# A change to a kernel

A Trainium2 kernel in raw Bass. Each change is traced through the code before it is run; then its result is given, and at the end why.

## The inputs

The reference program's inputs, by name, type and shape:

~~~text
x: float32 [8, 128, 128]
ctx_1024: float32 [8, 128, 128]
L0_attn_in_proj_w: float32 [512, 128]
L0_attn_conv_w: float32 [256, 1, 4]
L0_attn_conv_bias: float32 [256]
L0_attn_x_proj_w: float32 [40, 256]
L0_attn_dt_proj_w: float32 [256, 8]
L0_attn_dt_proj_bias: float32 [256]
L0_attn_A_log: float32 [256, 16]
L0_attn_D_skip: float32 [256]
L0_attn_convb_w: float32 [256, 1, 4]
L0_attn_convb_bias: float32 [256]
L0_attn_x_proj_b_w: float32 [40, 256]
L0_attn_dt_proj_b_w: float32 [256, 8]
L0_attn_dt_proj_b_bias: float32 [256]
L0_attn_A_b_log: float32 [256, 16]
L0_attn_D_b_skip: float32 [256]
L0_attn_out_proj_w: float32 [128, 256]
L0_xattn_Wq: float32 [128, 128]
L0_xattn_Wk: float32 [128, 128]
L0_xattn_Wv: float32 [128, 128]
L0_xattn_Wo: float32 [128, 128]
L0_ffn_gate_w: float32 [128, 8]
L0_ffn_w1: float32 [8, 128, 512]
L0_ffn_w2: float32 [8, 512, 128]
~~~

## The kernel

This version passes the check below. Parts that the changes do not touch are left out, as marked.

~~~python
from contextlib import ExitStack
import concourse.bass as bass
from concourse import mybir
F32 = mybir.dt.float32
BF16 = mybir.dt.bfloat16
U32 = mybir.dt.uint32
ALU = mybir.AluOpType
ACT = mybir.ActivationFunctionType
AX = mybir.AxisListType
P = 128
BANK = 512
EPS = 1e-5
def decoder_layer_kernel(nc, x, ctx_1024, in_proj_w, conv_w, conv_bias, x_proj_w, dt_proj_w, dt_proj_bias,
                         A_log, D_skip, convb_w, convb_bias, x_proj_b_w, dt_proj_b_w, dt_proj_b_bias,
                         A_b_log, D_b_skip, out_proj_w, Wq, Wk, Wv, Wo, gate_w, w1, w2, out):
    B, S, D = x.shape
    T = B * S
    TH = T // 2
    HB = B // 2
    DI = in_proj_w.shape[0] // 2
    NH = DI // P
    N = A_log.shape[1]
    R = dt_proj_w.shape[1]
    K = conv_w.shape[2]
    PAD = K - 1
    SP = S + 2 * PAD
    B3, C0, DT0 = 3 * N, 64, 96
    XM = DT0 + R
    VB = 6
    HEADS = 16
    DH = D // HEADS
    GH = 4
    CH = 8
    LAST = 2 * B + 6
    ROUTE0 = 2 * B + 3
    E = gate_w.shape[1]
    F = w1.shape[2]
    FC = F // P
    CAP = 160
    HC = CAP // 2
    SLOTS = E * CAP
    ST = SLOTS // P
    SCALE = float(DH) ** -0.5
    assert S == P and D == P and TH == BANK and NH == 2 and CH * S == 2 * BANK
    d_slots = nc.dram_tensor("dispatched_tokens", (SLOTS + T, D), F32).ap()
    d_expert = nc.dram_tensor("expert_outputs", (SLOTS + P, D), F32).ap()
    with ExitStack() as ctx:
        def sb(name, shape, dt=F32):
            return ctx.enter_context(nc.sbuf_tensor(name, shape, dt))
        def sem(name):
            return ctx.enter_context(nc.semaphore(name))
        bank = ctx.enter_context(nc.psum_tensor("bank", [P, 8, BANK], F32))
        ident = sb("ident", [P, P])
        x_tok = sb("x_tok", [P, B, D])
        ctx_tok = sb("ctx_tok", [P, B, D])
        b_row = sb("b_row", [P, 2, T])
        early = b_row[:, :, :].rearrange("p a t -> p (a t)")
        win = early[:, 0:512].rearrange("p (c d) -> p c d", c=2 * NH)
        wqkvo = early[:, 512:1024].rearrange("p (n d) -> p n d", n=4)
        wout = early[:, 1024:1280]
        xproj = early[0:R + 2 * N, 1280:1792].rearrange("p (a d) -> p a d", a=2)
        cw = sb("cw", [P, 2, NH, K])
        a_log = sb("a_log", [P, 2, NH, N])
        a_neg = sb("a_neg", [P, 2, NH, N])
        vec_rows = sb("vec_rows", [6 * NH, P])
        vec_cols = sb("vec_cols", [P, 6 * NH])
        dtw = sb("dtw", [P, 2, NH, XM])
        gate = sb("gate", [P, E])
        w1_sb = sb("w1_sb", [P, E, F])
        w2_sb = sb("w2_sb", [P, E, FC, D])
        xT = sb("xT", [P, B, SP])
        wkT = sb("wkT", [P, 2, K, P])
        winT = sb("winT", [P, 2 * NH, P])
        woutT = sb("woutT", [P, NH, D])
        xprojT = sb("xprojT", [P, 2, NH, XM])
        dtT = sb("dtT", [P, 2, NH, P])
        qkvT = sb("qkvT", [P, 3, D])
        woT = sb("woT", [P, HEADS // GH, D])
        diag_d = sb("diag_d", [P, 2, NH, P])
        sel = sb("sel", [B3, N, P], BF16)
        uT = sb("uT", [P, 2, NH, T])
        szT = sb("szT", [P, NH, T])
        sel_id = sb("sel_id", [B3, N])
        parts = sb("parts", [B3, 2, T], BF16)
        rows = sb("rows", [P, T])
        c_col = sb("c_col", [P, 2, B, N])
        acc = sb("acc", [P, VB, DI])
        y_part = wkT[:, :, :, :].rearrange("p a k d -> p a (k d)")
        soft_t = sb("soft_t", [P, T])
        delta = sb("delta", [P, 2, NH, T])
        du = uT
        arena = sb("arena", [P, 12, T])
        head_mask = sb("head_mask", [P, GH])
        group_mask = sb("group_mask", [P, HEADS // GH])
        k_maskT = sb("k_maskT", [P, B, GH, S])
        k_flat = k_maskT[:, :, :, :].rearrange("p b j k -> p (b j k)")
        v_pad = delta[:, :, :, :].rearrange("p a h t -> p (a h t)").rearrange("p (b h e) -> p b h e", b=B, h=HEADS)
        x1 = x_tok
        x2 = ctx_tok
        stats = sb("stats", [P, B, 6])
        moments = sb("moments", [P, B, 2])
        rstd = sb("rstd", [P, B])
        neg_half = sb("neg_half", [P, B])
        soft_buf = k_flat.rearrange("p (c t) -> p c t", t=T)
        soft = [[(soft_buf[:, 2 * h, :], soft_buf[:, 2 * h + 1, :], arena[:, 8 + h, :]) for h in range(NH)],
                [(soft_buf[:, 2 * h, :], soft_buf[:, 2 * h + 1, :], soft_buf[:, 2 * h, :]) for h in range(NH)]]
        soft_rest = [[soft_t[:, :], arena[:, 10, :]], [soft_t[:, :], soft_t[:, :]]]
        rmax = sb("rmax", [P, 2, CH])
        rsum = sb("rsum", [P, 3, CH])
        route = sb("route", [P, 3, B, E])
        route_b = sb("route_b", [P, 8, B])
        zeros = sb("zeros", [P, D])
        tri = sb("tri", [P, P], BF16)
        ones = sb("ones", [P, P], BF16)
        route_mask_bf = sb("route_mask_bf", [P, B, E], BF16)
        rev_e = sb("rev_e", [P, B, E])
        dump = sb("dump", [P, B])
        slot_u = sb("slot_u", [P, B], U32)
        take_u = sb("take_u", [P, B], U32)
        wk = arena[:, 8, :].rearrange("p (a k d) -> p a k d", a=2, k=K)
        u_pre = delta[:, 1, :, :]
        xi = k_flat[:, 0:B * SP].rearrange("p (b s) -> p b s", b=B)
        ctxT = arena[:, 10, :]
        dA = [[arena[:, 2 * (g % 2) + h, :] for h in range(NH)] for g in range(2)]
        dBx = [[arena[:, 4 + 2 * (g % 2) + h, :] for h in range(NH)] for g in range(2)]
        hs = [[arena[:, 8 + 2 * (g % 2) + h, :] for h in range(NH)] for g in range(2)]
        wo_pad = arena[:, 11, 0:BANK].rearrange("p (h e) -> p h e", h=HEADS)
        rests = soft_t[0:2 * N, :]
        y_rest = arena[:, 0, 0:BANK]
        yzT = uT[:, 0, :, :]
        res1 = arena[:, 8, :].rearrange("p (b d) -> p b d", b=B)
        x1T = arena[:, 9, :]
        q_maskT = uT[:, :, :, :].rearrange("p a h t -> p (a h) t")
        prob = [arena[:, c, :].rearrange("p (h k) -> p h k", h=CH) for c in range(3)]
        probT = [arena[:, 3 + c, :].rearrange("p (h k) -> p h k", h=CH) for c in range(2)]
        outT = [arena[:, 6, BANK * c:BANK * c + BANK] for c in range(2)]
        res2 = arena[:, 8, :].rearrange("p (b d) -> p b d", b=B)
        x2T = arena[:, 9, :]
        xe = arena[:, 0:2, :].rearrange("p a t -> p (a t)")[:, 0:SLOTS].rearrange("p (j d) -> p j d", j=ST)
        xeT = arena[:, 2:4, :].rearrange("p a t -> p (a t)")[:, 0:SLOTS]
        eoT = [arena[:, 9, CAP * k:CAP * k + CAP] for k in range(2)]
        hid = [arena[:, 4 + e, 0:FC * CAP].rearrange("p (c s) -> p c s", c=FC) for e in range(2)]
        eo = arena[:, 6:8, :].rearrange("p a (e s d) -> p (a e) s d", s=2, d=D)
        back = arena[:, 10, :].rearrange("p (b d) -> p b d", b=B)
        res3 = arena[:, 8, :].rearrange("p (b d) -> p b d", b=B)
        y_out = arena[:, 11, :].rearrange("p (b d) -> p b d", b=B)
        mamba_in = [(conv_w, conv_bias, x_proj_w, dt_proj_w, dt_proj_bias, A_log, D_skip),
                    (convb_w, convb_bias, x_proj_b_w, dt_proj_b_w, dt_proj_b_bias, A_b_log, D_b_skip)]
        def col(vec, h):
            return vec_cols[:, NH * vec + h:NH * vec + h + 1]
        x_in, win_in, small_in, wout_in = sem("x_in"), sem("win_in"), sem("small_in"), sem("wout_in")
        conv_w_in, small_gp_in = sem("conv_w_in"), sem("small_gp_in")
        ctx_in, attn_w_in, moe_w_in = sem("ctx_in"), sem("attn_w_in"), sem("moe_w_in")
        full = [sem(f"bank{i}_full") for i in range(8)]
        read = [sem(f"bank{i}_read") for i in range(8)]
        dve, act, pool = sem("dve_steps"), sem("act_steps"), sem("pool_steps")
        ident_ok, consts_ok, dtw_ok, pads_ok = sem("ident_ok"), sem("consts_ok"), sem("dtw_ok"), sem("pads_ok")
        wk_ok, diag_ok, sel_ok, head_mask_ok = sem("wk_ok"), sem("diag_ok"), sem("sel_ok"), sem("head_mask_ok")
        dt_rows_ok, parts_ok, a_exp, a_ok = sem("dt_rows_ok"), sem("parts_ok"), sem("a_exp"), sem("a_ok")
        rest_added, sel_id_ok = sem("rest_added"), sem("sel_id_ok")
        xpad_ok, conv_ok, silu_ok, e_used = sem("xproj_pad_ok"), sem("conv_ok"), sem("silu_ok"), sem("e_used")
        soft_in, delta_ok, du_ok = sem("softplus_terms"), sem("delta_ok"), sem("du_ok")
        b_bc, b_sb = sem("b_broadcast"), sem("b_in_sbuf")
        u_used = sem("u_used")
        dA_ok, dBx_ok, scanned = sem("dA_ok"), sem("dBx_ok"), sem("scanned")
        turned, acc_ok, part_ok, added = sem("turned"), sem("acc_ok"), sem("y_part_ok"), sem("added")
        var_ok, rstd_ok, x1_ok, x2_ok = sem("var_ok"), sem("rstd_ok"), sem("x1_ok"), sem("x2_ok")
        q_first_ok = sem("q_first_ok")
        exp_ok, sums_ok, prob_ok = sem("exp_ok"), sem("sums_ok"), sem("prob_ok")
        av_half = sem("av_half")
        wo_pad_ok, v_zero = sem("wo_pad_ok"), sem("v_zero")
        gate_d, gate_exp, route_mask = sem("gate_shifted"), sem("gate_exp"), sem("route_mask")
        slots_ok, zero_ok, dispatched = sem("slots_ok"), sem("zero_ok"), sem("dispatched")
        xe_in = [sem(f"xe_in{k}") for k in range(2)]
        take_ok, eo_out, y_ok, stored = sem("take_ok"), sem("eo_out"), sem("y_ok"), sem("stored")
        gathered = [sem(f"gathered_pair{k}") for k in range(B // 2)]
        plan = [("xT0", 0), ("xT1", 1), ("winT", 2), ("wkT0", 3)]
        plan += [("xi0", 0), ("xi1", 1), ("xproj", 6), ("u0_0", 4), ("u0_1", 5), ("dtw", 7), ("wkT1", 0), ("woutT", 1)]
        plan += [("x0_0", 2), ("x0_1", 3), ("qkv", 6), ("z00", 0), ("z01", 1), ("z10", 7), ("z11", 4), ("woT", 5)]
        plan += [("c0", 4)]
        plan += [(f"d0{h}{th}", 2 * h + th) for h in range(NH) for th in range(2)]
        plan += [("skip0_0", 7), ("skip0_1", 4), ("skip0_2", 5), ("y_rest", 6), ("u1_0", 2), ("u1_1", 3)]
        scan_from = len(plan)
        plan += [("x1_0", 7), ("x1_1", 7)]
        plan += [(f"d1{h}{th}", 7) for h in range(NH) for th in range(2)]
        plan += [("c1", 7), ("skip1_0", 7), ("skip1_1", 7), ("skip1_2", 7)]
        plan += [(f"yT{h}{th}", 2 * th + h) for th in range(2) for h in range(NH)]
        plan += [("ctxT0", 6), ("ctxT1", 7)]
        plan += [("o0", 4), ("o1", 5), ("k0", 0), ("v0", 1), ("k1", 2), ("v1", 3)]
        plan += [("x1T0", 6), ("q0", 4), ("x1T1", 7), ("s0", 0, 2), ("q1", 7), ("s1", 2, 2)]
        for i in range(LAST):
            if 1 <= i < 2 * B - 1:
                plan += [(f"s{i + 1}", 2 * ((i + 1) % 2), 2)]
            if 2 <= i < 2 * B + 2:
                plan += [(f"pT{i - 2}", 4, 2)]
            if i % 2 == 0 and 4 <= i < 2 * B + 4:
                plan += [(f"av{i // 2 - 2}", 6)]
            if i % 2 == 1 and 5 <= i < 2 * B + 5:
                plan += [(f"wo{i // 2 - 2}", 7)]
            if i == ROUTE0:
                plan += [("x2T0", 0), ("logits0", 1)]
        plan += [("count0", 2), ("x2T1", 3), ("logits1", 4), ("count1", 5)]
        plan += [("xeT0", 0), ("xeT1", 1), ("xeT2", 2)]
        for e in range(E + 2):
            plan += [(f"h{e}", 2 * (e % 2), 2)] if e < E else []
            plan += [(f"eoT{e - 1}", 4 + (e - 1) % 2)] if 1 <= e <= E else []
            plan += [(f"eo{e - 2}", 6 + e % 2)] if e >= 2 else []
        where, before, holder, uses = {}, {}, [None] * 8, [0] * 8
        for n, (name, i, *width) in enumerate(plan):
            if n == scan_from:
                held_at_scan, holder = holder[0:6], [None] * 6 + holder[6:8]
            banks = range(i, i + (width or [1])[0])
            where[name] = (i, uses[i])
            before[name] = sorted({holder[k] for k in banks} - {None})
            uses[i] += 1
            for k in banks:
                holder[k] = name
        def wait_read(eng, name):
            i, n = where[name]
            eng.wait_ge(read[i], n + 1)
        def to_fill(pe, name):
            for old in before[name]:
                wait_read(pe, old)
            return bank[:, where[name][0], :]
        def filled(name, last):
            last.then_inc(full[where[name][0]], 1)
        def to_read(eng, name):
            i, n = where[name]
            eng.wait_ge(full[i], n + 1)
            return bank[:, i, :]
        def was_read(name, last):
            last.then_inc(read[where[name][0]], 1)
        ROWS_AT, C_AT, D_AT, SKIP_AT = (1, 2), 9, (5, 6, 7, 8), (10, 12, 14)
        EXP_AT, REST_AT, ADD_AT, LN_AT, DELTA_AT, DU_AT = (7, 9), (8, 9), (9, 11), 11, (11, 13), 13
        def half(th):
            return slice(TH * th, TH * th + TH)
        def group(g):
            return slice(HB * g, HB * g + HB)
        def tiles(ap, n):
            return ap.rearrange("p (a c) -> p a c", a=n)
        def split_rests(eng, link, dr, th):
            cols = half(th)
            link(eng.tensor_copy(parts[0:2 * N, dr, cols], rests[:, cols]))
            link(eng.tensor_tensor(rests[0:N, cols], rests[0:N, cols], parts[0:N, dr, cols], ALU.subtract))
            eng.tensor_copy(parts[0:N, dr, cols], rests[0:N, cols]).then_inc(parts_ok, 1)
        def weigh_u(eng, dr, h):
            eng.wait_ge(delta_ok, NH * dr + h + 1)
            eng.wait_ge(u_used, dr + 1)
            eng.tensor_tensor(du[:, dr, h, :], delta[:, dr, h, :], uT[:, dr, h, :], ALU.mult).then_inc(du_ok, 1)
        block = ctx.enter_context(nc.Block())
        @block.sync
        def _(sp):
            sp.dma_start(x_tok[:, :, :], x.rearrange("b s d -> s b d")).then_inc(x_in, 16)
            sp.dma_start(win, in_proj_w.rearrange("(c p) d -> p c d", p=P)).then_inc(win_in, 16)
            for dr in range(2):
                sp.dma_start(cw[:, dr, :, :],
                             mamba_in[dr][0].rearrange("(h p) a k -> p h (a k)", p=P)).then_inc(conv_w_in, 16)
            for dr in range(2):
                _, cb, xp, _, dtb, _, dsk = mamba_in[dr]
                for v, vec in ((dr, cb), (2 + dr, dtb), (4 + dr, dsk)):
                    sp.dma_start(vec_rows[NH * v:NH * v + NH, :],
                                 vec.rearrange("(h p) -> h p", p=P)).then_inc(small_in, 16)
                sp.dma_start(xproj[:, dr, :], xp).then_inc(small_in, 16)
            sp.dma_start(wout, out_proj_w).then_inc(wout_in, 16)
            for n, w in enumerate((Wq, Wk, Wv, Wo)):
                sp.dma_start(wqkvo[:, n, :], w).then_inc(attn_w_in, 16)
            sp.dma_start(ctx_tok[:, :, :], ctx_1024.rearrange("b s d -> s b d")).then_inc(ctx_in, 16)
            sp.dma_start(gate[:, :], gate_w).then_inc(moe_w_in, 16)
            sp.dma_start(w1_sb[:, :, :], w1.rearrange("e d f -> d e f")).then_inc(moe_w_in, 16)
            sp.dma_start(w2_sb[:, :, :, :], w2.rearrange("e (c p) d -> p e c d", p=P)).then_inc(moe_w_in, 16)
            sp.wait_ge(consts_ok, 1)
            sp.dma_start(d_slots[0:SLOTS, :].rearrange("(j p) d -> p j d", p=P),
                         zeros[:, :].unsqueeze(1).to_broadcast([P, ST, D])).then_inc(zero_ok, 16)
            sp.dma_start(d_expert[SLOTS:SLOTS + P, :], zeros[:, :]).then_inc(zero_ok, 16)
            sp.wait_ge(dispatched, 16 * B)
            d_xe = d_slots[0:SLOTS, :].rearrange("(j p) d -> p j d", p=P)
            sp.dma_start(xe[:, 0:4, :], d_xe[:, 0:4, :]).then_inc(xe_in[0], 16)
            sp.dma_start(xe[:, 4:ST, :], d_xe[:, 4:ST, :]).then_inc(xe_in[1], 16)
            d_eo = d_expert[0:SLOTS, :].rearrange("(e s p) d -> p e s d", e=E, s=2)
            for e in range(0, E, 2):
                wait_read(sp, f"eo{e}")
                wait_read(sp, f"eo{e + 1}")
                sp.dma_start(d_eo[:, e:e + 2, :, :], eo[0:HC, e:e + 2, :, :]).then_inc(eo_out, 16)
            for g in range(2):
                sp.wait_ge(y_ok, HB * (g + 1))
                sp.dma_start(out[HB * g:HB * g + HB].rearrange("b s d -> s b d"),
                             y_out[:, group(g), :]).then_inc(stored, 16)
            sp.wait_ge(stored, 32)
        @block.gpsimd
        def _(gp):
            steps = [0]
            def link(ins):
                steps[0] += 1
                ins.then_inc(pool, 1)
                gp.wait_ge(pool, steps[0])
            link(gp.memset(ident[:, :], 0.0))
            gp.affine_select(out=ident[:, :], in_=ident[:, :], compare_op=ALU.not_equal, fill=1.0, base=0,
                             pattern=[[-1, P]], channel_multiplier=1).then_inc(ident_ok, 1)
            for dr in range(2):
                gp.dma_start(dtw[:, dr, :, DT0:XM],
                             mamba_in[dr][3].rearrange("(h p) r -> p h r", p=P)).then_inc(small_gp_in, 16)
                gp.dma_start(a_log[:, dr, :, :],
                             mamba_in[dr][5].rearrange("(h p) n -> p h n", p=P)).then_inc(small_gp_in, 16)
            gp.memset(xT[:, :, 0:PAD], 0.0).then_inc(pads_ok, 1)
            gp.memset(xT[:, :, PAD + S:SP], 0.0).then_inc(pads_ok, 1)
            gp.memset(dtw[:, :, :, 0:DT0], 0.0).then_inc(dtw_ok, 1)
            gp.memset(xi[:, :, 0:PAD], 0.0).then_inc(pads_ok, 1)
            gp.memset(xi[:, :, PAD + S:SP], 0.0).then_inc(pads_ok, 1)
            gp.memset(xprojT[:, :, :, :], 0.0).then_inc(xpad_ok, 1)
            link(gp.memset(wo_pad, 0.0))
            gp.wait_ge(attn_w_in, 64)
            gp.tensor_copy(wo_pad[:, :, 0:DH], wqkvo[:, 3, :].rearrange("p (h e) -> p h e", h=HEADS)).then_inc(wo_pad_ok, 1)
            gp.memset(zeros[:, :], 0.0).then_inc(consts_ok, 1)
            gp.memset(neg_half[:, :], -0.5).then_inc(consts_ok, 1)
            gp.memset(ones[:, :], 1.0).then_inc(consts_ok, 1)
            link(gp.memset(tri[:, :], 1.0))
            gp.affine_select(out=tri[:, :], in_=tri[:, :], compare_op=ALU.is_ge, fill=0.0, base=0,
                             pattern=[[1, P]], channel_multiplier=-1).then_inc(consts_ok, 1)
            gp.iota(rev_e[:, :, :], pattern=[[0, B], [-1, E]], base=E, channel_multiplier=0,
                    allow_small_or_imprecise_dtypes=True).then_inc(consts_ok, 1)
            gp.iota(dump[:, :], pattern=[[S, B]], base=SLOTS, channel_multiplier=1,
                    allow_small_or_imprecise_dtypes=True).then_inc(consts_ok, 1)
            wait_read(gp, "xproj")
            for dr in range(2):
                for h in range(NH):
                    last = gp.tensor_scalar(diag_d[:, dr, h, :], ident[:, :], col(4 + dr, h), None, ALU.mult)
            last.then_inc(diag_ok, 1)
            gp.wait_ge(sel_id_ok, 1)
            gp.tensor_copy(sel[:, :, :], sel_id[:, :].unsqueeze(2).to_broadcast([B3, N, P])).then_inc(sel_ok, 1)
            for th in range(2):
                wait_read(gp, f"x0_{th}")
                split_rests(gp, link, 0, th)
            def add_rest(dr, h):
                gp.wait_ge(e_used, NH * dr + h + 1)
                relu = soft[dr][h][1]
                if dr == 0:
                    for th in range(2):
                        wait_read(gp, f"d0{h}{th}")
                gp.tensor_tensor(relu, relu, soft_rest[dr][h], ALU.add).then_inc(rest_added, 1)
            add_rest(0, 0)
            def dbx_step(g, slot, dr, restarts=False):
                gp.wait_ge(b_sb, g + 1)
                for h in range(NH):
                    if isinstance(g, int) and g == 0:
                        gp.wait_ge(du_ok, h + 1)
                    if not isinstance(g, int) or g >= 2:
                        gp.wait_ge(scanned, NH * (g - 2) + h + 1)
                    if restarts:
                        edge = (S - 1) * dr
                        link(gp.memset(tiles(dA[slot][h], B)[:, :, edge:edge + 1], 0.0))
                    gp.tensor_tensor(dBx[slot][h], du[:, dr, h, :], b_row[:, slot, :], ALU.mult).then_inc(dBx_ok, 1)
            for g in range(N):
                dbx_step(g, g % 2, 0, restarts=g < 2)
                if g in ADD_AT:
                    h = ADD_AT.index(g)
                    add_rest(1, h)
                if g == DU_AT:
                    weigh_u(gp, 1, 0)
            gp.wait_ge(du_ok, 2 * NH)
            for j in range(2):
                dbx_step(N + j, j, 1, restarts=True)
            with gp.Fori(1, N // 2, 1) as i:
                for j in range(2):
                    dbx_step(N + 2 * i + j, j, 1)
            def rstd_of(norm, g):
                gp.wait_ge(var_ok, B * norm + HB * g + HB)
                link(gp.tensor_scalar(rstd[:, group(g)], moments[:, group(g), 1], EPS, None, ALU.add))
                gp.tensor_tensor(rstd[:, group(g)], rstd[:, group(g)], neg_half[:, group(g)],
                                 ALU.pow).then_inc(rstd_ok, 1)
            def rstds(norm):
                for g in range(2):
                    rstd_of(norm, g)
            gp.wait_ge(dA_ok, NH * 2 * N)
            gp.memset(v_pad[:, :, :, DH:32], 0.0).then_inc(v_zero, 1)
            rstds(0)
            for i in range(2 * B):
                gp.wait_ge(sums_ok, i + 1)
                gp.tensor_tensor(prob[i % 3], prob[i % 3], rsum[:, i % 3, :].unsqueeze(2).to_broadcast([P, CH, S]),
                                 ALU.mult).then_inc(prob_ok, 1)
            rstds(1)
            gp.wait_ge(zero_ok, 32)
            for g in range(2):
                gp.wait_ge(slots_ok, g + 1)
                for b in range(HB * g, HB * g + HB):
                    gp.indirect_dma_start(d_slots, bass.IndirectOffsetOnAxis(slot_u[:, b:b + 1], 0),
                                          x2[:, b, :], None).then_inc(dispatched, 16)
            gp.wait_ge(take_ok, 2)
            gp.wait_ge(eo_out, 16 * (E // 2))
            for b in range(B):
                gp.indirect_dma_start(back[:, b, :], None, d_expert,
                                      bass.IndirectOffsetOnAxis(take_u[:, b:b + 1], 0)).then_inc(gathered[b // 2], 16)
            rstds(2)
        @block.scalar
        def _(sc):
            def evacuate(name, dst, rearranged=lambda ap: ap, func=ACT.Copy, **how):
                was_read(name, sc.activation(dst, rearranged(to_read(sc, name)), func, **how))
            evacuate("xT1", xT[:, group(1), PAD:PAD + S], lambda ap: tiles(ap, HB))
            evacuate("winT", winT[:, :, :], lambda ap: tiles(ap, 2 * NH))
            evacuate("wkT0", wkT[:, 0, :, :], lambda ap: tiles(ap, K))
            for th in range(2):
                evacuate(f"xi{th}", xi[:, group(th), PAD:PAD + S], lambda ap: tiles(ap, HB))
            def silu_u(dr):
                for th in range(2):
                    evacuate(f"u{dr}_{th}", uT[:, dr, 0, half(th)], func=ACT.Silu, bias=col(dr, 0))
                sc.wait_ge(conv_ok, dr + 1)
                sc.activation(uT[:, dr, 1, :], u_pre[:, dr, :], ACT.Silu, bias=col(dr, 1)).then_inc(silu_ok, 1)
            wait_read(sc, "xproj")
            silu_u(0)
            evacuate("dtw", dtT[DT0:XM, :, :, :].rearrange("p a h e -> p (a h) e"),
                     lambda ap: tiles(ap, 2 * NH)[DT0:XM, :, :])
            def copy_rows(dr, th):
                sc.activation(rows[C0:XM, half(th)], to_read(sc, f"x{dr}_{th}")[C0:XM, :],
                              ACT.Copy).then_inc(dt_rows_ok, 1)
            def copy_c(dr):
                evacuate(f"c{dr}", c_col[:, dr, :, :], lambda ap: tiles(ap[:, 0:B * N], B))
            def absolute(dr, h, th):
                sc.activation(soft[dr][h][0][:, half(th)], to_read(sc, f"d{dr}{h}{th}"), ACT.Abs,
                              bias=col(2 + dr, h)).then_inc(act, 1)
            def exp_abs(dr, h):
                e = soft[dr][h][0]
                sc.wait_ge(act, 2 * NH * dr + 2 * h + 2)
                sc.activation(e, e, ACT.Exp, scale=-1.0).then_inc(soft_in, 1)
            def log_one_plus(dr, h):
                e, _, ln = soft[dr][h]
                sc.wait_ge(soft_in, 2 * NH * dr + NH)
                if dr:
                    sc.wait_ge(e_used, NH * dr + h + 1)
                sc.activation(ln, e, ACT.Ln, bias=1.0).then_inc(soft_in, 1)
            for th in range(2):
                copy_rows(0, th)
            evacuate("qkv", qkvT[:, :, :], lambda ap: tiles(ap[:, 0:3 * D], 3))
            for h in range(NH):
                for th in range(2):
                    evacuate(f"z{h}{th}", szT[:, h, half(th)], func=ACT.Silu)
            evacuate("woT", woT[:, :, :], lambda ap: tiles(ap, HEADS // GH))
            copy_c(0)
            sc.wait_ge(conv_ok, 2)
            for h in range(NH):
                for th in range(2):
                    absolute(0, h, th)
            sc.wait_ge(small_gp_in, 16 * 4)
            sc.activation(a_neg[:, :, :, :], a_log[:, :, :, :], ACT.Exp).then_inc(a_exp, 1)
            for h in range(NH):
                exp_abs(0, h)
            for h in range(NH):
                log_one_plus(0, h)
            def y_parts(g, n, slot, dr):
                sc.wait_ge(turned, 4 * g + 4)
                if not isinstance(g, int) or g >= 2:
                    sc.wait_ge(added, g - 1)
                for b in range(VB, B):
                    at = DI * (b - VB)
                    last = sc.activation(y_part[:, slot, at:at + DI], bank[:, 5, at:at + DI], ACT.Copy,
                                         scale=c_col[:, dr, b, bass.ds(n, 1)])
                last.then_inc(part_ok, 1)
            def copy_b(g, slot):
                sc.wait_ge(b_bc, g + 1)
                if not isinstance(g, int) or g >= 2:
                    sc.wait_ge(dBx_ok, NH * (g - 1))
                sc.activation(b_row[:, slot, :], bank[:, 0:2, :].rearrange("p a t -> p (a t)"),
                              ACT.Copy).then_inc(b_sb, 1)
            def scan_step(g, n, slot, dr, ahead=True):
                inner = slice(1 - dr, S - dr)
                for h in range(NH):
                    if isinstance(g, int) and g == 0:
                        sc.wait_ge(delta_ok, h + 1)
                    if not isinstance(g, int) or g >= 2:
                        sc.wait_ge(scanned, NH * (g - 2) + h + 1)
                    sc.activation(tiles(dA[slot][h], B)[:, :, inner], tiles(delta[:, dr, h, :], B)[:, :, inner],
                                  ACT.Exp, scale=a_neg[:, dr, h, bass.ds(n, 1)]).then_inc(dA_ok, 1)
                if ahead:
                    copy_b(g + 1, 1 - slot)
            copy_b(0, 0)
            sc.wait_ge(a_ok, 1)
            wait_read(sc, "c0")
            for pair in range(VB // 2):
                evacuate(f"skip0_{pair}", acc[:, 2 * pair:2 * pair + 2, :], lambda ap: tiles(ap, 2))
            for g in range(N):
                scan_step(g, g, g % 2, 0)
                if g == 1:
                    silu_u(1)
                if g >= 2:
                    y_parts(g - 2, g - 2, g % 2, 0)
                if g - 1 in ROWS_AT:
                    copy_rows(1, ROWS_AT.index(g - 1))
                if g - 1 == C_AT:
                    copy_c(1)
                if g - 1 in D_AT:
                    h, th = D_AT.index(g - 1) // 2, D_AT.index(g - 1) % 2
                    absolute(1, h, th)
                    evacuate(f"d1{h}{th}", soft[1][h][1][:, half(th)], func=ACT.Relu, bias=col(3, h))
                if g in EXP_AT:
                    exp_abs(1, EXP_AT.index(g))
                if g == LN_AT:
                    for h in range(NH):
                        log_one_plus(1, h)
            sc.wait_ge(delta_ok, 2 * NH)
            for j in range(2):
                scan_step(N + j, j, j, 1)
                y_parts(N + j - 2, N + j - 2, j, 0)
            with sc.Fori(1, N // 2 - 1, 1) as i:
                for j in range(2):
                    scan_step(N + 2 * i + j, 2 * i + j, j, 1)
                    y_parts(N + 2 * i + j - 2, 2 * i + j - 2, j, 1)
            for j in range(2):
                scan_step(2 * N - 2 + j, N - 2 + j, j, 1, ahead=(j == 0))
                y_parts(2 * N - 4 + j, N - 4 + j, j, 1)
            for j in range(2):
                y_parts(2 * N - 2 + j, N - 2 + j, j, 1)
            evacuate("y_rest", y_rest)
            for g in range(2):
                evacuate(f"ctxT{g}", ctxT[:, half(g)])
            for g in range(2):
                sc.wait_ge(head_mask_ok, 2)
                src = tiles(to_read(sc, f"k{g}"), HB)
                for j in range(GH):
                    last = sc.activation(k_maskT[:, group(g), j, :], src, ACT.Copy, scale=head_mask[:, j:j + 1])
                was_read(f"k{g}", last)
                evacuate(f"v{g}", v_pad[:, group(g), :, 0:DH].rearrange("p b h e -> p (b h) e"),
                         lambda ap: tiles(ap, HB * HEADS))
            sc.wait_ge(q_first_ok, 1)
            src = to_read(sc, "q0")
            for g in range(2, HEADS // GH):
                last = sc.activation(q_maskT[:, g, half(0)], src, ACT.Copy, scale=group_mask[:, g:g + 1])
            was_read("q0", last)
            evacuate("x1T1", x1T[:, half(1)])
            def route_exp(g):
                sc.wait_ge(gate_d, g + 1)
                sc.activation(route[:, 1, group(g), :], route[:, 0, group(g), :], ACT.Exp).then_inc(gate_exp, 1)
            for i in range(LAST):
                if i < 2 * B:
                    wait_read(sc, f"s{i}")
                    for h in range(CH):
                        last = sc.activation(prob[i % 3][:, h, :], prob[i % 3][:, h, :], ACT.Exp, scale=SCALE,
                                             accum_out=rsum[:, i % 3, h:h + 1])
                    last.then_inc(exp_ok, 1)
                if 2 <= i < 2 * B + 2:
                    c = i - 2
                    to_read(sc, f"pT{c}")
                    if c >= 2:
                        if c % 2:
                            to_read(sc, f"av{c // 2 - 1}")
                        else:
                            sc.wait_ge(av_half, c // 2)
                    was_read(f"pT{c}", sc.activation(probT[c % 2].rearrange("p h k -> p (h k)"),
                                                     bank[:, 4:6, :].rearrange("p a t -> p (a t)"), ACT.Copy))
                if i % 2 == 0 and 4 <= i < 2 * B + 4:
                    b = i // 2 - 2
                    if b >= 2:
                        to_read(sc, f"wo{b - 2}")
                    evacuate(f"av{b}", outT[b % 2])
                if i == ROUTE0 + 1:
                    route_exp(0)
            evacuate("x2T1", x2T[:, half(1)])
            route_exp(1)
            evacuate("xeT0", xeT[:, 0:BANK])
            evacuate("xeT2", xeT[:, 2 * BANK:SLOTS], lambda ap: ap[:, 0:SLOTS - 2 * BANK])
            for e in range(E):
                to_read(sc, f"h{e}")
                if e >= 2:
                    to_read(sc, f"eoT{e - 2}")
                i = where[f"h{e}"][0]
                was_read(f"h{e}", sc.activation(
                    hid[e % 2], bank[:, i:i + 2, :].rearrange("p a (c s) -> p (a c) s", c=2)[:, :, 0:CAP], ACT.Relu))
        @block.tensor
        def _(pe):
            def turn(dst, src):
                return pe.transpose(dst, src, ident[0:src.shape[0], 0:src.shape[0]])
            def turn_group(name, sources):
                dst = to_fill(pe, name)
                for n, src in enumerate(sources):
                    last = turn(dst[0:src.shape[1], src.shape[0] * n:src.shape[0] * (n + 1)], src)
                filled(name, last)
            pe.wait_ge(ident_ok, 1)
            pe.wait_ge(x_in, 16)
            for g in range(2):
                turn_group(f"xT{g}", [x_tok[:, b, :] for b in range(HB * g, HB * g + HB)])
            pe.wait_ge(win_in, 16)
            turn_group("winT", [win[:, c, :] for c in range(2 * NH)])
            pe.wait_ge(wk_ok, K)
            turn_group("wkT0", [wk[:, 0, k, :] for k in range(K)])
            pe.wait_ge(pads_ok, 4)
            for g in range(2):
                wait_read(pe, f"xT{g}")
            wait_read(pe, "winT")
            def project_in(name, c, th):
                dst = to_fill(pe, name)
                filled(name, pe.matmul(dst, winT[:, c, :], xT[:, group(th), PAD:PAD + S], start=True, stop=True))
            for th in range(2):
                project_in(f"xi{th}", 1, th)
            def conv(dr):
                wait_read(pe, f"wkT{dr}")
                for th in range(2):
                    dst = to_fill(pe, f"u{dr}_{th}")
                    for k in range(K):
                        off = k if dr == 0 else 2 * PAD - k
                        last = pe.matmul(dst, wkT[:, dr, k, :], xT[:, group(th), off:off + S],
                                         start=(k == 0), stop=(k == K - 1))
                    filled(f"u{dr}_{th}", last)
            pe.wait_ge(small_in, 16 * 8)
            dst = to_fill(pe, "xproj")
            RX = R + 2 * N
            for j in range(2 * NH):
                turn(dst[:, RX * j:RX * (j + 1)], xproj[:, j // NH, P * (j % NH):P * (j % NH) + P])
            filled("xproj", turn(dst[:, 256:256 + 6 * NH], vec_rows[:, :]))
            conv(0)
            pe.wait_ge(dtw_ok, 1)
            pe.wait_ge(small_gp_in, 16 * 4)
            turn_group("dtw", [dtw[:, j // NH, j % NH, :] for j in range(2 * NH)])
            pe.wait_ge(wk_ok, 2 * K)
            turn_group("wkT1", [wk[:, 1, k, :] for k in range(K)])
            pe.wait_ge(wout_in, 16)
            turn_group("woutT", [wout[:, P * h:P * h + P] for h in range(NH)])
            def project_rows(dr, th):
                wait_read(pe, f"u{dr}_{th}")
                pe.wait_ge(silu_ok, dr + 1)
                dst = to_fill(pe, f"x{dr}_{th}")
                for h in range(NH):
                    last = pe.matmul(dst[0:XM, :], xprojT[:, dr, h, :], uT[:, dr, h, half(th)],
                                     start=(h == 0), stop=(h == NH - 1))
                filled(f"x{dr}_{th}", last)
            def turn_c(dr):
                pe.wait_ge(dt_rows_ok, 2 * dr + 2)
                dst = to_fill(pe, f"c{dr}")
                for b in range(B):
                    last = pe.transpose(dst[:, N * b:N * b + N], rows[C0:C0 + N, S * b:S * b + S],
                                        ident[C0:C0 + N, C0:C0 + N])
                filled(f"c{dr}", last)
            def project_delta(dr, h, th):
                pe.wait_ge(dt_rows_ok, 2 * dr + th + 1)
                dst = to_fill(pe, f"d{dr}{h}{th}")
                filled(f"d{dr}{h}{th}", pe.matmul(dst, dtT[DT0:XM, dr, h, :], rows[DT0:XM, half(th)],
                                                  start=True, stop=True))
            def skip(dr, pair):
                pe.wait_ge(diag_ok, 1)
                rest = pair == VB // 2
                if rest and dr:
                    dst = bank[:, 6, :]
                else:
                    dst = to_fill(pe, "y_rest" if rest else f"skip{dr}_{pair}")
                for n in range(2 * NH):
                    b, h = 2 * pair + n // NH, n % NH
                    last = pe.matmul(dst[:, P * n:P * n + P], uT[:, dr, h, S * b:S * b + S], diag_d[:, dr, h, :],
                                     start=(n == 0 and not (rest and dr)), stop=False, skip_group_check=True)
                if rest:
                    last.then_inc(u_used, 1)
                else:
                    filled(f"skip{dr}_{pair}", last)
            wait_read(pe, "xproj")
            wait_read(pe, "dtw")
            for th in range(2):
                project_rows(0, th)
            pe.wait_ge(attn_w_in, 64)
            turn_group("qkv", [wqkvo[:, n, :] for n in range(3)])
            for h in range(NH):
                for th in range(2):
                    project_in(f"z{h}{th}", NH + h, th)
            pe.wait_ge(wo_pad_ok, 1)
            turn_group("woT", [wo_pad[:, GH * g:GH * g + GH, :].rearrange("p h e -> p (h e)") for g in range(HEADS // GH)])
            turn_c(0)
            for h in range(NH):
                for th in range(2):
                    project_delta(0, h, th)
            for pair in range(B // 2):
                skip(0, pair)
            def to_all(dr, n, done):
                for th in range(2):
                    last = pe.matmul(bank[:, th, :], sel[:, bass.ds(n, 1), :].rearrange("p a m -> p (a m)"),
                                     parts[:, dr, half(th)], start=True, stop=True)
                last.then_inc(done, 1)
            def add_part(g, slot):
                pe.wait_ge(part_ok, g + 1)
                return pe.matmul(bank[:, 6, :], ident[:, :], y_part[:, slot, :], start=False, stop=False,
                                 skip_group_check=True)
            def b_ahead(g, dr, n):
                pe.wait_ge(b_sb, g + 2)
                to_all(dr, n, b_bc)
            def scan_step(g, slot):
                static = isinstance(g, int)
                pe.wait_ge(scanned, NH * g + NH)
                if static and g == 0:
                    wait_read(pe, "u1_0")
                    wait_read(pe, "u1_1")
                for pair in range(B // 2):
                    if not static or g >= 1:
                        if pair < VB // 2:
                            pe.wait_ge(acc_ok, VB * (g - 1) + 2 * pair + 2)
                        else:
                            pe.wait_ge(part_ok, g)
                    for n in range(2 * NH):
                        b, h = 2 * pair + n // NH, n % NH
                        last = turn(bank[:, 2 + pair, P * n:P * n + P], hs[slot][h][:, S * b:S * b + S])
                    last.then_inc(turned, 1)
                if not static or g >= 2:
                    add_part(g - 2, slot).then_inc(added, 1)
# ... lines 696 to 706 left out
            for g in range(N):
                if g == N - 2:
                    pe.wait_ge(parts_ok, 4)
                b_ahead(g, (g + 2) // N, (g + 2) % N)
                if g in ROWS_AT:
                    project_rows(1, ROWS_AT.index(g))
                if g == C_AT:
                    turn_c(1)
                if g in D_AT:
                    project_delta(1, D_AT.index(g) // 2, D_AT.index(g) % 2)
                if g in SKIP_AT:
                    pair = SKIP_AT.index(g)
                    skip(1, pair)
                    if pair == VB // 2 - 1:
# ... lines 721 to 755 left out
            def turn_x1(g):
                pe.wait_ge(x1_ok, HB * (g + 1))
                turn_group(f"x1T{g}", [x1[:, b, :] for b in range(HB * g, HB * g + HB)])
            def queries(g):
                wait_read(pe, f"x1T{g}")
                dst = to_fill(pe, f"q{g}")
                filled(f"q{g}", pe.matmul(dst, qkvT[:, 0, :], x1T[:, half(g)], start=True, stop=True))
# ... lines 763 to 772 left out
            def scores(i):
                b, c = i // 2, i % 2
                to_fill(pe, f"s{i}")
                wait_read(pe, f"k{b // HB}")
                if i:
                    wait_read(pe, f"q{b // HB}")
                else:
                    pe.wait_ge(q_first_ok, 1)
                for g in (2 * c, 2 * c + 1):
                    last = pe.matmul(bank[:, g, :], q_maskT[:, g, S * b:S * b + S],
                                     k_maskT[:, b, :, :].rearrange("p j k -> p (j k)"), start=True, stop=True)
                filled(f"s{i}", last)
            def turn_probs(i):
                pe.wait_ge(prob_ok, i + 1)
                to_fill(pe, f"pT{i}")
                for h in range(CH):
                    last = turn(bank[:, 4 + h // 4, S * (h % 4):S * (h % 4) + S], prob[i % 3][:, h, :])
                filled(f"pT{i}", last)
# ... lines 791 to 803 left out
            def gate_logits(g):
                pe.wait_ge(x2_ok, HB * (g + 1))
                turn_group(f"x2T{g}", [x2[:, b, :] for b in range(HB * g, HB * g + HB)])
                pe.wait_ge(moe_w_in, 48)
                dst = to_fill(pe, f"logits{g}")
                wait_read(pe, f"x2T{g}")
                for b in range(HB):
                    t0 = TH * g + S * b
                    last = pe.matmul(dst[:, E * b:E * b + E], x2T[:, t0:t0 + S], gate[:, :], start=True, stop=True)
                filled(f"logits{g}", last)
# ... lines 814 to 882 left out
        def _(ve):
            steps = [0]
            def link(ins):
                steps[0] += 1
                ins.then_inc(dve, 1)
                ve.wait_ge(dve, steps[0])
            def evacuate(name, dst, rearranged=lambda ap: ap):
                was_read(name, ve.tensor_copy(dst, rearranged(to_read(ve, name))))
# ... lines 891 to 898 left out
            def conv(dr):
                pre = tiles(u_pre[:, dr, :], B)
                for k in range(K):
                    off = k if dr == 0 else 2 * PAD - k
                    src, tap = xi[:, :, off:off + S], cw[:, dr, 1, k:k + 1]
                    if k == 0:
                        link(ve.tensor_scalar(pre, src, tap, None, ALU.mult))
                    else:
                        last = ve.scalar_tensor_tensor(pre, src, tap, pre, ALU.mult, ALU.add)
                        if k < K - 1:
                            link(last)
                last.then_inc(conv_ok, 1)
# ... lines 911 to 934 left out
            def split_rows(dr, th):
                cols = half(th)
                src = to_read(ve, f"x{dr}_{th}")
                link(ve.tensor_copy(parts[:, dr, cols], src[0:B3, :]))
                ve.wait_ge(dt_rows_ok, 2 * dr + th + 1)
                was_read(f"x{dr}_{th}", ve.tensor_tensor(rests[:, cols], src[0:2 * N, :],
                                                         parts[0:2 * N, dr, cols], ALU.subtract))
                if dr:
                    wait_read(ve, f"x{dr}_{th}")
                    split_rests(ve, link, dr, th)
            def log1p_rest(dr, h):
                ve.wait_ge(parts_ok, 2 * dr + 2)
                e, rest = soft[dr][h][0], soft_rest[dr][h]
                ve.wait_ge(soft_in, 2 * NH * dr + h + 1)
                link(ve.tensor_scalar(rest, e, 1.0, -1.0, ALU.add, ALU.add))
                ve.tensor_tensor(rest, e, rest, ALU.subtract).then_inc(e_used, 1)
            def sum_delta(dr, h):
                _, relu, ln = soft[dr][h]
                ve.wait_ge(soft_in, 2 * NH * dr + NH + h + 1)
                ve.tensor_tensor(delta[:, dr, h, :], relu, ln, ALU.add).then_inc(delta_ok, 1)
# ... lines 955 to 974 left out
            def scan_step(g, slot, dr):
                for h in range(NH):
                    ve.wait_ge(dA_ok, NH * g + h + 1)
                    ve.wait_ge(dBx_ok, NH * g + h + 1)
                    if not isinstance(g, int) or g >= 2:
                        ve.wait_ge(turned, 4 * (g - 1))
                    o, a, v = hs[slot][h], dA[slot][h], dBx[slot][h]
                    if dr:
                        o, a, v = o[:, ::-1], a[:, ::-1], v[:, ::-1]
                    ve.tensor_tensor_scan(o, a, v, 0.0, ALU.mult, ALU.add).then_inc(scanned, 1)
            def sum_y(g, n, dr):
                for b in range(VB):
                    ve.wait_ge(turned, 4 * g + b // 2 + 1)
                    if isinstance(g, int) and g == 0:
                        wait_read(ve, f"skip0_{b // 2}")
                    else:
                        ve.wait_ge(acc_ok, VB * (g - 1) + b + 1)
                    at = DI * (b % 2)
                    ve.scalar_tensor_tensor(acc[:, b, :], bank[:, 2 + b // 2, at:at + DI],
                                            c_col[:, dr, b, bass.ds(n, 1)], acc[:, b, :],
                                            ALU.mult, ALU.add).then_inc(acc_ok, 1)
            wait_read(ve, "c0")
            for g in range(N):
                scan_step(g, g % 2, 0)
                if g >= 1:
                    sum_y(g - 1, g - 1, 0)
                if g - 1 in ROWS_AT:
                    split_rows(1, ROWS_AT.index(g - 1))
                if g in SKIP_AT:
                    k = SKIP_AT.index(g)
                    src = tiles(to_read(ve, f"skip1_{k}"), 2)
                    ve.wait_ge(acc_ok, VB * g)
# ... lines 1007 to 1034 left out
            def moments_of(res, b):
                link(ve.bn_stats(stats[:, b, :], res[:, b, :]))
                ve.bn_aggr(moments[:, b, :], stats[:, b, :]).then_inc(var_ok, 1)
            def normalize(res, dst, norm, g, done):
                ve.wait_ge(rstd_ok, 2 * norm + g + 1)
                for b in range(HB * g, HB * g + HB):
                    ve.tensor_scalar(dst[:, b, :], res[:, b, :], moments[:, b, 0:1], rstd[:, b:b + 1],
                                     ALU.subtract, ALU.mult).then_inc(done, 1)
# ... lines 1043 to 1052 left out
            def mask_queries(th, groups):
                src = to_read(ve, f"q{th}")
                for g in groups:
                    last = ve.tensor_scalar(q_maskT[:, g, half(th)], src, group_mask[:, g:g + 1], None, ALU.mult)
                return last
            mask_queries(0, range(2)).then_inc(q_first_ok, 1)
            def shift_scores(i):
                c = i % 2
                to_read(ve, f"s{i}")
                src = bank[:, 2 * c:2 * c + 2, :].rearrange("p a (j k) -> p (a j) k", j=GH)
                if i >= 3:
                    to_read(ve, f"pT{i - 3}")
                if i >= 2:
                    wait_read(ve, f"s{i - 2}")
                link(ve.tensor_reduce(rmax[:, c, :], src, AX.X, ALU.max))
                was_read(f"s{i}", ve.tensor_tensor(prob[i % 3], src, rmax[:, c, :].unsqueeze(2).to_broadcast([P, CH, S]),
                                                   ALU.subtract))
            def invert_sums(i):
                ve.wait_ge(exp_ok, i + 1)
                ve.reciprocal(rsum[:, i % 3, :], rsum[:, i % 3, :]).then_inc(sums_ok, 1)
            def over_e(ap):
                return ap.unsqueeze(2).to_broadcast([P, HB, E])
# ... lines 1075 to 1146 left out
_INS = ["x", "ctx_1024", "L0_attn_in_proj_w", "L0_attn_conv_w", "L0_attn_conv_bias", "L0_attn_x_proj_w",
# ... lines 1148 to 1151 left out
def kernel(**inputs):
# ... lines 1153 to 1158 left out
    for name in _INS:
        a = _np.ascontiguousarray(inputs[name])
        arrays[f"in_{name}"] = a
        args.append(nc.dram_tensor(f"in_{name}", a.shape, _mybir.dt.from_np(a.dtype), kind="ExternalInput").ap())
    shape = inputs["x"].shape
    args.append(nc.dram_tensor("out_0", shape, _mybir.dt.from_np(_np.dtype("float32")), kind="ExternalOutput").ap())
# ... lines 1165 to 1168 left out
~~~

## The check

Each version is built for the chip and then run in the instruction-level simulator with its race detector on. The run must end, and the outputs must be finite and agree with the reference within bounds. A version can fail by a data race, a semaphore race, a deadlock, NaN or inf, wrong values, a read of memory that it has not written, or a refusal by the build. The simulator fills memory that was never written with NaN and refuses most reads of bytes that still belong to an earlier tile.

## Change 1, to the kernel above

~~~diff
--- before.py
+++ after.py
@@ -230,7 +230,7 @@
             return bank[:, i, :]
         def was_read(name, last):
             last.then_inc(read[where[name][0]], 1)
-        ROWS_AT, C_AT, D_AT, SKIP_AT = (1, 2), 9, (5, 6, 7, 8), (10, 12, 14)
+        ROWS_AT, C_AT, D_AT, SKIP_AT = (1, 2), 13, (5, 6, 7, 8), (9, 10, 11)
         EXP_AT, REST_AT, ADD_AT, LN_AT, DELTA_AT, DU_AT = (7, 9), (8, 9), (9, 11), 11, (11, 13), 13
         def half(th):
             return slice(TH * th, TH * th + TH)
~~~

### Trace

1. The diff has one hunk, one line. `C_AT` goes from 9 to 13, which moves `turn_c(1)` on PE (g = 13) and `copy_c(1)` on ACT (`g - 1 == C_AT`, so g = 14). `SKIP_AT` goes from (10, 12, 14) to (9, 10, 11), which moves `skip(1, pair)` on PE and the `skip1_k` reads on DVE. Everything touched lives in PSUM bank 7 and uses `full[7]`, `read[7]`, `c_col[:, 1]`, `rows` and `acc`. `plan` is unchanged.

2. Users of bank 7, from `plan` in list order up to the scan: `("dtw", 7)` is use 0, `("z10", 7)` use 1, `("skip0_0", 7)` use 2. After `scan_from`: `x1_0` 3, `x1_1` 4, `d100` 5, `d101` 6, `d110` 7, `d111` 8, `c1` 9, `skip1_0` 10, `skip1_1` 11, `skip1_2` 12. The two-bank entries come later in `plan`, so they do not alter these numbers. At `scan_from` the holder of bank 7 is kept by `holder = [None] * 6 + holder[6:8]`, so the chain is unbroken.

3. Hence `before["skip1_0"] == ["c1"]`, and `before["c1"] == ["d111"]`. `to_fill(pe, "skip1_0")` runs `wait_read(pe, "c1")`, which is `eng.wait_ge(read[i], n + 1)` with i = 7 and n = 9: wait until `read[7] >= 10`.

4. First trips on PE. g = 1, 2 run `project_rows(1, 0)` and `project_rows(1, 1)`; g = 5..8 run the four `project_delta`. These fill uses 3 to 8 in plan order. ACT frees the d1 uses at its g = 6..9 through `evacuate(f"d1{h}{th}", ...)`, one increment each; `absolute` increments only `act`. The x1 uses are freed by DVE in `split_rows`. No order is disturbed up to g = 8.

5. Trip g = 9 on PE. `b_ahead(9, 0, 11)` comes first, then `if g == C_AT` is false (13), `g in D_AT` is false, and `g in SKIP_AT` holds with pair = 0. `skip(1, 0)` has `rest` false, so `dst = to_fill(pe, f"skip{dr}_{pair}")`. PE waits for `read[7] >= 10`.

6. Question: can `read[7]` reach 10 by another route? Increments available: dtw 1, z10 2, skip0_0 3, x1_0 4, x1_1 5, four d1 gives 9. The tenth can only be `was_read("c1")` or a later use. `c1` is read by ACT in `copy_c(1)`, through `to_read`, which waits `full[7] >= 10`. `full[7]` has had 9 fills by then. The tenth fill is `filled("c1", last)` in `turn_c(1)`, issued on PE at g = 13, behind the blocked wait on the same queue. A read of `skip1_0` needs `full[7] >= 11`. Nothing closes the question: the wait is never met.

7. Check that the old order was consistent: C at 9, skips at 10, 12, 14 gave c1 before skip1_0, matching `plan`. The new constants put skip1_0 four trips ahead of c1 while the plan still lists c1 first.

8. How the other engines stop. DVE at g = 9 reaches `to_read(ve, f"skip1_{k}")` with k = 0 and waits for `full[7] >= 11`, which PE never gives. ACT waits in `y_parts` on `turned` counts that PE's later scan steps would produce, so its g = 14 `copy_c(1)` is never reached. GPSIMD stalls on `b_sb` or `scanned` once these stop advancing. All engines are waiting and no semaphore moves.

9. Remaining places, briefly. Had the wait passed, ACT would read c1 at g = 14, ahead of the first use of `c_col[:, 1]` in step N, so that move is not a fault by itself. The `skip1` input `uT[:, 1]` needs `silu_u(1)`, issued by ACT at g = 1, and `project_rows(1, ...)` has already waited for `silu_ok` on PE. `weigh_u` waits `u_used`, raised by the rest skip in left-out lines; that point comes after the blockage. The `acc` ordering uses `ve.wait_ge(acc_ok, VB * g)`, which follows the blocked read.

10. Could a race be reported earlier? Up to g = 8 every instruction and wait is the same as before on all engines, and at g = 9 PE issues no skip matmul before its wait. No changed access takes place ahead of the stall. The left-out lines of the PE and DVE loops come after the quoted calls or concern other buffers; the circular wait rests on printed lines only. The Trainium skill's hang page lists an unsatisfiable set of semaphore waits as a first cause of a kernel-level hang, and this is one. The forecast is a deadlock on every schedule: PE at g = 9 would wait for a read of `c1`, whose fill stands behind it in PE's own program.

Verdict before the run: it deadlocks (chance of passing: 2 in 100).

### Result

The version deadlocked.

~~~text
DeadlockException: Deadlock detected!
simulate(): machine quiescent with 22 timeline(s) still parked — deadlock:
  Core 0: ACT waits for PE, PE waits for ACT.
  The program has branches, so an instruction said to be still to come may never run.
  Core 0: ACT is stuck at I-621 (EventSemaphore, just before kernel.py:460): b_broadcast (Sem149) is 12 and must be >= 13. PE I-1563 (Matmult, kernel.py:668) would add 1, but comes 23 instructions after I-1534, where PE is stuck; 7 more instructions would add to it.
  Core 0: PE is stuck at I-1534 (Matmult, kernel.py:643): bank7_read (Sem124) is 9 and must be >= 10. ACT I-667 (Activation, kernel.py:396) would add 1, but comes 32 instructions after I-621, where ACT is stuck; 18 more instructions would add to it.
  Core 0: SP is stuck at I-77 (DMACopy, kernel.py:277): dispatched (Sem175) is 0 and must be >= 128. PL I-353 (DMACopy, kernel.py:385) would add 16, but comes 66 instructions after I-217, where PL is stuck; 7 more instructions would add to it.
  Core 0: PL is stuck at I-217 (TensorTensor, 
~~~

## Trying a fix

Steps 3 to 6 hold: PE's `bank7_read` is 9 and must be >= 10, needing the read of `c1`. ACT's line is `b_broadcast` 12 of 13, in `copy_b`; PL's is cut. The repair must list bank 7's uses in the new issue order, keeping both new constants.

~~~diff
--- before.py
+++ after.py
@@ -184,5 +184,5 @@
         plan += [("x1_0", 7), ("x1_1", 7)]
         plan += [(f"d1{h}{th}", 7) for h in range(NH) for th in range(2)]
-        plan += [("c1", 7), ("skip1_0", 7), ("skip1_1", 7), ("skip1_2", 7)]
+        plan += [("skip1_0", 7), ("skip1_1", 7), ("skip1_2", 7), ("c1", 7)]
         plan += [(f"yT{h}{th}", 2 * th + h) for th in range(2) for h in range(NH)]
         plan += [("ctxT0", 6), ("ctxT1", 7)]
~~~

`skip1_0` becomes use 9 and waits only for `d111`, which ACT frees in its trip 9; `c1` becomes use 12 and waits for DVE's read of `skip1_2`. `ctxT1` then follows `c1` by the computed `before`. The risk is a left-out line that relied on a skip fill to imply that `c1` was read, but `dA_ok` of step N comes from ACT after `copy_c(1)`, so order likely survives. Chance of passing: 90 in 100.

The patched version passed the check.

The pass bears out that matching `plan` to the issue order cures the fault, with both new constants kept. The forecast's "waits only for `d111`" holds for `to_fill`; `skip` also runs `pe.wait_ge(diag_ok, 1)`. Its doubt about left-out readers of `c1` was a guess; the run reported no race there. The patch gives up no part of the change, and the patched version was not run on a chip.

## Why change 1 failed

The deciding rule comes from the code: `before` is built in `plan` order, and `to_fill` waits for the read of the previous holder of the bank, so PE has to issue the fills of one bank in that order. Before the change, trip 9 for `c1` and trips 10, 12 and 14 for the skips kept it.

On a chip. The waits are ordinary semaphore waits in the program, so a chip would hang too.

The trace in hindsight. The forecast of a deadlock was right. Steps 3, 5 and 6 decided it, and the recount of uses 0 to 12 in step 2 holds.

Step 1 is false in "Everything touched lives in PSUM bank 7": `c_col`, `rows` and `acc` are in SBUF, and the rest skip of direction 1, which likely moves with `SKIP_AT` in left-out lines, writes bank 6 and raises `u_used`. The forecast did not rest on it.

Step 8 is false in "ACT waits in `y_parts` on `turned` counts". The message has ACT short of `b_broadcast` 13, which is `copy_b(12)` inside `scan_step(11, ...)`, ahead of `y_parts(9, ...)` in that trip.

Step 8's place for DVE stays likely only, since the printed message breaks off before any line for it. Its "GPSIMD stalls on `b_sb` or `scanned`" is probably false: before `dbx_step(12, ...)` waits for `b_sb`, trip 11 runs `add_rest(1, 1)`, which waits for `e_used` to reach 4. DVE would likely raise that in `log1p_rest(1, 1)`, called in left-out lines after the `skip1_0` read.

Step 9 leans on left-out lines for the call of the rest skip. The result settles step 10's doubt about an earlier race: the deadlock was what was reported. The patched version keeps both moves and passed, so the check found no second fault behind the first.

To carry over. When constants move the trips at which one PSUM bank is filled, list that bank's entries in `plan` order and check that each engine's program meets them in the same order, since `to_fill` waits for the previous holder's read.
